# A change to a kernel

A Trainium2 kernel in raw Bass for eight cores. Each change is traced through the code before it is run; then its result is given, and at the end why.

## The inputs

The reference program's inputs, by name, type and shape, before any split over the cores:

~~~text
x: float32 [32, 512, 512]
cond_1024: float32 [32, 512]
mask_BxS_bk0: bool [32, 512]
L0_cond_ada_w: float32 [512, 1536]
L0_cond_ada_b: float32 [1536]
L0_cond_ssm_w1: float32 [512, 512]
L0_cond_ssm_b1: float32 [512]
L0_cond_ssm_w2: float32 [512, 512]
L0_cond_ssm_b2: float32 [512]
L0_cond_bwd_w1: float32 [512, 512]
L0_cond_bwd_b1: float32 [512]
L0_cond_bwd_w2: float32 [512, 512]
L0_cond_bwd_b2: float32 [512]
L0_cond_ffada_w: float32 [512, 1536]
L0_cond_ffada_b: float32 [1536]
L0_cond_ff_w1: float32 [512, 1024]
L0_cond_ff_b1: float32 [1024]
L0_cond_ff_w2: float32 [1024, 512]
L0_cond_ff_b2: float32 [512]
~~~

## The kernel

This version passes the check below. Parts that the changes do not touch are left out, as marked.

~~~python
from contextlib import ExitStack
import concourse.bass as bass
from concourse import mybir
F32 = mybir.dt.float32
BF16 = mybir.dt.bfloat16
F32R = mybir.dt.float32r
U32 = mybir.dt.uint32
I32 = mybir.dt.int32
ALU = mybir.AluOpType
ACT = mybir.ActivationFunctionType
AX = mybir.AxisListType
CORES = 8
P = 128
EPS = 1e-6
# ... lines 15 to 21 stand in the diff
    K = D // P
    J = 4
    W = J * P
    N = C // J
    LAST = N - 1
    PER = P // B
    HID = ff_w1.shape[1]
    M = HID // P
    HALF = M // 2
    G = 3
    SLOTS = G * P
    GROUP = [min(P, CAP - P * g) for g in range(G)]
    RING = 3
    NOT_MASKED = float(4 * T)
    TURN_AFTER = [2, 3, 4, 5]
    LATE_TURN_AFTER = [3, 4, 5, 6]
# ... lines 38 to 40 left out
    with ctx:
        def sb(name, shape, dt=F32):
            return ctx.enter_context(nc.sbuf_tensor(name, shape, dt))
        def sem(name):
            return ctx.enter_context(nc.semaphore(name))
# ... lines 46 to 50 left out
        y_hi, y_lo = sb("y_hi", [P, K, W], F32R), sb("y_lo", [P, K, W], F32R)
        whole = sb("whole", [P, 2, W])
        xhat = sb("xhat", [P, J, D])
# ... lines 54 to 56 left out
        scale_a, shift_a, gate_a, b2_a = [table_a[:, i, :] for i in range(4)]
        gate_b, gate_b2 = [table_b[:, i, :] for i in range(2)]
        scaleT, shiftT = sb("scaleT", [P, K, B]), sb("shiftT", [P, K, B])
# ... lines 60 to 71 left out
        upto, before, ones = halves[:, 0:P], halves[:, P:2 * P], halves[:, 2 * P:3 * P]
# ... lines 73 to 75 left out
        stat_all = sb("stat_all", [P, P, 2, J])
# ... lines 77 to 80 left out
        mask_u8 = sb("mask_u8", [P, C], mask.dtype)
# ... lines 82 to 92 left out
        stats, mean_var = sb("stats", [P, J, 6]), sb("mean_var", [P, J, 2])
        var_eps, minus_half = sb("var_eps", [P, J]), sb("minus_half", [P, J])
        stat = sb("stat", [P, 2, J])
        rstd = stat[:, 1, :]
        ps_o = [ctx.enter_context(nc.psum_tensor(f"ps_o{j}", [P, 512], F32)) for j in range(J)]
        ps_h = [ctx.enter_context(nc.psum_tensor(f"ps_h{i}", [P, 512], F32)) for i in range(2)]
        ps_x = [ctx.enter_context(nc.psum_tensor(f"ps_x{i}", [P, 512], F32)) for i in range(2)]
# ... lines 100 to 102 left out
        stat_d = nc.dram_tensor("stat_rows", [P, 2 * J], F32).ap()
# ... lines 104 to 106 left out
        mask_in, cond_in, rows_in, columns_in, b2_in, ff_b2_in = (
            sem("mask_in"), sem("cond_in"), sem("rows_in"), sem("columns_in"), sem("b2_in"), sem("ff_b2_in"))
# ... lines 109 to 114 left out
        xa_in, norm_stored = sem("xa_in"), sem("norm_stored")
# ... lines 116 to 122 left out
        first_done, kept, mods_done, tables_ready, gate_b2_ready, b2_summed = (
            sem("first_done"), sem("kept"), sem("mods_done"), sem("tables_ready"), sem("gate_b2_ready"),
# ... lines 125 to 127 left out
        ring_hi_ready, ring_lo_ready, ring_used = sem("ring_hi_ready"), sem("ring_lo_ready"), sem("ring_used")
        dve_step, waited = sem("dve_step"), sem("waited")
        mask_ready, totals_ps, totals_ready, ranks_ps, col_hot_ready, found_ps, tok_ready = (
            sem("mask_ready"), sem("totals_ps"), sem("totals_ready"), sem("ranks_ps"), sem("col_hot_ready"),
            sem("found_ps"), sem("tok_ready"))
        counts_ready, over_ready, over_zeroed, over_gated = (
            sem("counts_ready"), sem("over_ready"), sem("over_zeroed"), sem("over_gated"))
        again, again_raw, again_hi, again_lo, again_in, again_stored = (
# ... lines 136 to 143 stand in the diff
        class Pipe:
            def __init__(self, tag):
                self.stats_done = sem(f"{tag}_stats_done")
                self.mean_done = sem(f"{tag}_mean_done")
                self.var_ready = sem(f"{tag}_var_ready")
                self.rstd_ready = sem(f"{tag}_rstd_ready")
                self.scaled = sem(f"{tag}_scaled")
                self.xhat_ready = sem(f"{tag}_xhat_ready")
                self.x_turned = sem(f"{tag}_x_turned")
                self.shifted = sem(f"{tag}_shifted")
                self.y_hi_ready = sem(f"{tag}_y_hi_ready")
                self.y_lo_ready = sem(f"{tag}_y_lo_ready")
# ... lines 156 to 168 left out
        def x_tile(t):
            return x_sb[:, J * (t % 2):J * (t % 2) + J, :]
# ... lines 171 to 173 left out
        def to_all(vec):
            return vec.rearrange("(o d) -> o d", o=1).to_broadcast([P, vec.shape[0]])
        def to_rows(vec):
            return vec.rearrange("(o d) -> o d", o=1).to_broadcast([B, vec.shape[0]])
# ... lines 178 to 192 left out
        xa, xc, over, ssm_rows = raw[:, 2, :, :], raw[:, 2, 0:G, :], raw[:, 3, :, :], raw[:, 0, 0:G, :]
        thirds = [x_tile(1), xhat[:, :, :], raw[:, 0, :, :], raw[:, 1, :, :]]
        tables = [gate_b, scale_a, shift_a, gate_a]
        third_banks = [ps_o[0], ps_o[1], ps_x[0], ps_x[1]]
        @block.sync
        def _(sp):
            sp.dma_start(mask_u8[:, :], mask.rearrange("b s -> (b s)").rearrange("(p c) -> p c", c=C)
# ... lines 200 to 202 left out
            for i in range(4):
                c, k = (1, 0)[i // 2], K // 2 * (i % 2)
                sp.dma_start(early[:, i // 2, k:k + K // 2, :], third(ffada_w, c)[:, k:k + K // 2, :]
                             ).then_inc(early_in[i], DMA)
            def w1_columns(w):
                return w.rearrange("(k p) n -> p k n", p=P)
            def w2_rows(w):
                return w.rearrange("(m p) n -> p m n", p=P)
            for i in range(2):
                sp.dma_start(raw[:, 0, :, 2 * P * i:2 * P * i + 2 * P],
                             w1_columns(ff_w1[:, 2 * P * i:2 * P * i + 2 * P])).then_inc(w1_in[i], DMA)
            sp.dma_start(raw[:, 1, :, :], w1_columns(ff_w1[:, D:HID])).then_inc(w1_in[2], DMA)
            sp.dma_start(raw[:, 2, :, :], w2_rows(ff_w2[0:D, :])).then_inc(w2_in[0], DMA)
# ... lines 216 to 221 stand in the diff
                sp.dma_start(to[0:B, :], to_rows(vec)).then_inc(rows_in, DMA)
            def load_third(i, w, c):
                sp.dma_start(thirds[i], third(w, c)).then_inc(third_in[i], DMA)
            load_third(0, ffada_w, 2)
            sp.wait_ge(b.x_turned, K)
            load_third(1, ada_w, 1)
            sp.wait_ge(w1_lo_ready, HALF)
            load_third(2, ada_w, 0)
            sp.wait_ge(w1_lo_ready, M)
            load_third(3, ada_w, 2)
            sp.dma_start(b2_a, to_all(ssm_b2)).then_inc(b2_in, DMA)
            sp.dma_start(gate_b2, to_all(bwd_b2)).then_inc(b2_in, DMA)
# ... lines 234 to 239 stand in the diff
            sp.wait_ge(b2_summed, 1)
            sp.dma_start(gate_b2, to_all(ff_b2)).then_inc(ff_b2_in, DMA)
            sp.wait_ge(parts_done, 5)
# ... lines 243 to 267 stand in the diff
            sp.wait_ge(out_stored[1], DMA)
            load_x(3)
            for g in range(G):
                sp.wait_ge(a.out_ready, g + 1)
                sp.dma_start(ssm_d[P * g:P * g + GROUP[g], :], ssm_rows[0:GROUP[g], g, :]).then_inc(rows_stored, DMA)
            masked = outside(sp)
            store_out(2)
            for j in range(J - 1):
                sp.wait_ge(b.out_ready, J * LAST + j + 1)
                sp.dma_start(out_cols[:, J * LAST + j, :], x_tile(LAST)[:, j, :]).then_inc(out_stored[LAST], DMA)
            for i, (_, part) in enumerate(last_halves):
                sp.wait_ge(b.out_ready, C + i)
                sp.dma_start(out_cols[:, C - 1, part], x_tile(LAST)[:, J - 1, part]).then_inc(out_stored[LAST], DMA)
# ... lines 281 to 283 left out
            with sp.If(masked > CAP):
                all_stored()
                sp.sem_inc(again, 1)
                for r, (first, second) in enumerate((((ssm_w1, bwd_w1), (ssm_w2, bwd_w2)),
                                                     ((ff_w1[:, 0:D], ff_w1[:, D:HID]),
                                                      (ff_w2[0:D, :], ff_w2[D:HID, :])))):
# ... lines 290 to 295 left out
                    for t in range(N):
# ... lines 297 to 300 left out
                        sp.dma_start(x_tile(0), of[:, J * t:J * t + J, :]).then_inc(again_in, DMA)
                        sp.wait_ge(g_.out_ready, J * s + J)
                        to = out_cols if r else mid_cols
                        sp.dma_start(to[:, J * t:J * t + J, :], x_tile(0)).then_inc(again_stored, DMA)
# ... lines 305 to 307 left out
        def _(pool):
# ... lines 309 to 322 left out
            def power(pipe, t):
                for i, (first, end) in enumerate(((0, J - 1), (J - 1, J))):
                    pool.wait_ge(pipe.var_ready, 2 * t + i + 1)
                    nc.gpsimd.tensor_tensor(out=rstd[:, first:end], in0=var_eps[:, first:end],
                                            in1=minus_half[:, first:end], op=ALU.pow).then_inc(pipe.rstd_ready, 1)
            power(b, 0)
            for m in range(M):
                pool.wait_ge(w1_hi_ready, m + 1)
                nc.gpsimd.tensor_tensor(w1_cut(w1_lo, m), raw_w1(m), w1_cut(w1_hi, m).bitcast(F32), ALU.subtract
                                        ).then_inc(w1_lo_ready, 1)
            for m in range(M):
                pool.wait_ge(w2_hi_ready, m + 1)
                nc.gpsimd.tensor_tensor(w2_lo[:, m, :], raw_w2(m), w2_hi[:, m, :].bitcast(F32), ALU.subtract
                                        ).then_inc(w2_lo_ready, 1)
            pool.wait_ge(b2_in, 2 * DMA)
# ... lines 338 to 343 stand in the diff
            for g in range(G):
                nc.gpsimd.indirect_dma_start(
                    out=xc[0:GROUP[g], g, :], out_offset=None, in_=norm_d,
                    in_offset=bass.IndirectOffsetOnAxis(ap=tok_no[0:GROUP[g], g:g + 1], axis=0)
                ).then_inc(xc_in[g], DMA)
            power(b, 2)
            for i in range(2 * M):
                pool.wait_ge(ring_hi_ready, i + 1)
                if i < M:
                    to, cut = ring_w1(ring_lo, i), ring_w1(ring_hi, i)
                else:
                    to, cut = ring_lo[:, i % RING, :], ring_hi[:, i % RING, :]
                nc.gpsimd.tensor_tensor(to, ring_raw(i), cut.bitcast(F32), ALU.subtract).then_inc(ring_lo_ready, 1)
# ... lines 357 to 371 left out
        def _(act):
# ... lines 373 to 376 left out
            with nc.allow_non_contiguous_dma(reason="rows of 512 bytes"):
                for vec in (ff_b1, ssm_b1, bwd_b1, ffada_b[D:2 * D], ffada_b[0:D]):
# ... lines 379 to 384 left out
            def cut(to, of):
                return nc.scalar.activation(to, of, ACT.Copy)
            def cut_w1(m):
                cut(w1_cut(w1_hi, m), raw_w1(m)).then_inc(w1_hi_ready, 1)
            def cut_w2(m):
                act.wait_ge(w2_in[m // HALF], DMA)
                cut(w2_hi[:, m, :], raw_w2(m)).then_inc(w2_hi_ready, 1)
            def cut_input(pipe, ready, t, banks=(0, 1, 0, 1), of=ps_x, width=W, chunks=range(K)):
                for k in chunks:
                    act.wait_ge(ready, K * t + k + 1)
                    cut(y_hi[:, k, 0:width], of[banks[k]][:, 0:width]).then_inc(pipe.y_hi_ready, 1)
# ... lines 396 to 406 left out
            for i in range(2):
                act.wait_ge(parts_done, i + 1)
                for part in (slice(0, D // 2), slice(D // 2, D)):
                    cut(whole[:, i, part], ps_x[i][:, part]).then_inc(parts_ready, 1)
            act.wait_ge(w1_in[0], DMA)
            cut_w1(0)
            cut_input(b, b.shifted, 0, range(K), ps_o, W, (0,))
            cut_w1(1)
            cut_input(b, b.shifted, 0, range(K), ps_o, W, range(1, K))
# ... lines 416 to 423 left out
                        cut_w1(HALF + i)
                    elif i < HALF + M:
                        cut_w2(i - HALF)
            cut_hidden(b, 0, b1_b, ACT.Gelu_apprx_tanh, W, cut_weights)
            for i in range(4):
                act.wait_ge(mods_done, i + 1)
                if tables[i] is scale_a:
                    last = nc.scalar.activation(tables[i], third_banks[i][:, :], ACT.Identity, bias=one[:, 0:1])
# ... lines 432 to 438 stand in the diff
                act.wait_ge(ssm_in[i // HALF], DMA)
                if i < RING:
                    act.wait_ge(tok_ready, 1)
                elif i - RING < M:
                    act.wait_ge(a.h_summed, i - RING + 1)
                else:
                    act.wait_ge(ring_used, i - RING - M + 1)
                to = ring_w1(ring_hi, i) if i < M else ring_hi[:, i % RING, :]
                cut(to, ring_raw(i)).then_inc(ring_hi_ready, 1)
            for i in range(RING):
                cut_ring(i)
            cut_input(a, a.x_turned, 0, (0, 1, 0, 1), ps_x, CAP)
# ... lines 451 to 455 left out
            for k in range(K):
                act.wait_ge(b.shifted, K * 2 + k + 1)
                cut(y_hi[:, k, :], xhat[:, k, :]).then_inc(b.y_hi_ready, 1)
# ... lines 459 to 461 left out
            act.wait_ge(b.y_lo_ready, 3 * K)
            for f in range(K // 2):
                cut(xhat[:, f, 0:CAP], ps_o[f][:, 0:CAP]).then_inc(so_copied, 1)
            for t in (2, 3):
                cut_hidden(b, t, b1_b, ACT.Gelu_apprx_tanh)
                if t < LAST:
                    cut_input(b, b.shifted, t + 1)
            masked = outside(act)
            with act.If(masked > CAP):
                act.wait_ge(again, 1)
                for r in range(2):
# ... lines 473 to 475 left out
                    for m in range(M):
                        cut(w1_cut(w1_hi, m), raw_w1(m)).then_inc(again_hi, 1)
                    for m in range(M):
                        cut(w2_hi[:, m, :], raw_w2(m)).then_inc(again_hi, 1)
                    for t in range(N):
                        if r:
                            cut_input(g_, g_.shifted, t)
                        else:
                            cut_input(g_, g_.x_turned, t)
# ... lines 485 to 487 left out
        def _(dve):
# ... lines 489 to 495 left out
            def measure(pipe, t, tokens, arrived=None):
                def variance(first, end):
                    dve.wait_ge(pipe.mean_done, J * t + end)
                    nc.vector.tensor_scalar(var_eps[:, first:end], mean_var[:, first:end, 1], EPS, None, ALU.add
                                            ).then_inc(pipe.var_ready, 1)
                for j in range(J + 1):
                    if j < J:
                        if arrived:
                            dve.wait_ge(arrived[j], DMA)
                        nc.vector.bn_stats(stats[:, j, :], tokens[:, j, :]).then_inc(pipe.stats_done, 1)
                    if j:
                        dve.wait_ge(pipe.stats_done, J * t + j)
                        nc.vector.bn_aggr(mean_var[:, j - 1, :], stats[:, j - 1, :]).then_inc(pipe.mean_done, 1)
                    if j == J - 1:
                        variance(0, j)
                    if j == J:
                        variance(j - 1, j)
            def scale(pipe, t, tokens, to, by, columns=range(J)):
                dve.wait_ge(pipe.mean_done, J * t + J)
                for j in columns:
                    nc.vector.scalar_tensor_tensor(out=to[:, j, :], in0=tokens[:, j, :], scalar=mean_var[:, j, 0:1],
                                                   in1=by, op0=ALU.subtract, op1=ALU.mult).then_inc(pipe.scaled, 1)
            def normal(pipe, t, to, plus):
                for j in range(J):
                    dve.wait_ge(pipe.rstd_ready, 2 * t + 1 + (j == J - 1))
                    dve.wait_ge(pipe.scaled, J * t + j + 1)
                    nc.vector.scalar_tensor_tensor(out=to[:, j, :], in0=to[:, j, :], scalar=rstd[:, j:j + 1],
                                                   in1=plus, op0=ALU.mult, op1=ALU.add).then_inc(pipe.xhat_ready, 1)
            def centre(pipe, t, tokens):
                dve.wait_ge(pipe.mean_done, J * t + J)
                for j in range(J):
                    dve.wait_ge(pipe.rstd_ready, 2 * t + 1 + (j == J - 1))
                    nc.vector.tensor_scalar(xhat[:, j, :], tokens[:, j, :], mean_var[:, j, 0:1], rstd[:, j:j + 1],
                                            ALU.subtract, ALU.mult).then_inc(pipe.xhat_ready, 1)
            def with_stat(i, op):
                whole_tile = xhat[:, :, :].rearrange("n k (j p) -> n k j p", j=J)
                by = stat_all[:, :, i:i + 1, :].rearrange("n p o j -> n o j p").to_broadcast([P, K, J, P])
                return nc.vector.tensor_tensor(whole_tile, whole_tile, by, op)
            def by_token(bank):
                return bank[:, :].rearrange("p (j b q) -> p j b q", j=J, b=B)
            def to_tokens(table):
                return table.rearrange("p (o b u) -> p o b u", o=1, u=1).to_broadcast([P, J, B, PER])
            def modulate(pipe, t, k, bank, by, turned):
                dve.wait_ge(pipe.x_turned, K * turned + k + 1)
                nc.vector.tensor_tensor(by_token(bank), by_token(bank), to_tokens(by), ALU.mult).then_inc(pipe.scaled, 1)
            def add_shift(pipe, t, k, bank, plus):
                dve.wait_ge(pipe.scaled, K * t + k + 1)
                nc.vector.tensor_tensor(by_token(bank), by_token(bank), to_tokens(plus), ALU.add).then_inc(pipe.shifted, 1)
            def chunk_input(pipe, t, k, turned):
                modulate(pipe, t, k, ps_x[k % 2], scaleT[:, k, :], turned)
                add_shift(pipe, t, k, ps_x[k % 2], shiftT[:, k, :])
            def low_input(pipe, t, banks=(0, 1, 0, 1), of=ps_x, width=W, chunks=range(K)):
                for k in chunks:
                    dve.wait_ge(pipe.y_hi_ready, K * t + k + 1)
# ... lines 550 to 555 stand in the diff
                    nc.vector.tensor_tensor(h_lo[:, m, 0:width], whole[:, m % 2, 0:width],
                                            h_hi[:, m, 0:width].bitcast(F32), ALU.subtract
                                            ).then_inc(pipe.h_lo_ready, 1)
                    between(m)
            def find_1():
                dve.wait_ge(mask_in, DMA)
                dve.wait_ge(consts_set, 5)
                nc.vector.tensor_copy(mask_bf[:, :], mask_u8[:, :]).then_inc(mask_ready, 1)
                link(nc.vector.tensor_copy(mask_f[:, :], mask_u8[:, :]))
                nc.vector.tensor_scalar(unmasked[:, :], mask_f[:, C - J:C], -NOT_MASKED, NOT_MASKED, ALU.mult, ALU.add)
# ... lines 566 to 570 left out
            def find_2():
# ... lines 572 to 576 left out
                nc.vector.scalar_tensor_tensor(out=counts[0:1, 0:1], in0=other_count[:, :], scalar=float(T),
                                               in1=last_count[:, :], op0=ALU.mult, op1=ALU.add
                                               ).then_inc(counts_ready, 1)
            def find_3():
# ... lines 581 to 584 left out
                nc.vector.tensor_tensor(edges[:, 0:1], edges[:, 1:2], col_total[:, :], ALU.subtract)
                link(nc.vector.tensor_scalar(in_col, slot_no, edges[:, 1:2], None, ALU.is_lt))
                nc.vector.scalar_tensor_tensor(out=col_hot, in0=slot_no, scalar=edges[:, 0:1], in1=in_col,
                                               op0=ALU.is_ge, op1=ALU.mult).then_inc(col_hot_ready, 1)
                nc.vector.tensor_tensor(over_no[:, :], ps_h[1][:, 3 * P:3 * P + J], unmasked[:, :], ALU.add
                                        ).then_inc(over_ready, 1)
            def find_4():
# ... lines 592 to 594 left out
                link(nc.vector.tensor_tensor(upto_slot, found[:, :, 0:P - 1], slots.to_broadcast([P, G, P - 1]),
                                             ALU.is_le))
                link(nc.vector.tensor_reduce(place[:, :], upto_slot, AX.X, ALU.add))
                nc.vector.scalar_tensor_tensor(out=tok_no[:, :], in0=place[:, :], scalar=float(J),
                                               in1=found[:, :, P - 1], op0=ALU.mult, op1=ALU.add
# ... lines 600 to 608 left out
            measure(b, 0, x_tile(0), [x0_in[j // 2] for j in range(J)])
            centre(b, 0, x_tile(0))
# ... lines 611 to 615 left out
            def keep(i, table, bank, bias, plus, first, end):
                dve.wait_ge(first_done, i + 1)
                bias = bias[:, first:end].rearrange("p (k o) -> p k o", o=1).to_broadcast([P, end - first, B])
# ... lines 619 to 623 left out
            keep(0, scaleT, ps_o[K - 1], scale_col, 1.0, 0, K)
            for k in range(K - 1):
                modulate(b, 0, k, ps_o[k], scaleT[:, k, :], 0)
            keep(1, shiftT, ps_h[1], shift_col, 0.0, 0, 1)
            add_shift(b, 0, 0, ps_o[0], shiftT[:, 0, :])
            keep(2, shiftT, ps_x[1], shift_col, 0.0, 1, K)
            add_shift(b, 0, 1, ps_o[1], shiftT[:, 1, :])
            modulate(b, 0, K - 1, ps_o[K - 1], scaleT[:, K - 1, :], 0)
            for k in range(2, K):
                add_shift(b, 0, k, ps_o[k], shiftT[:, k, :])
            low_input(b, 0, range(K), ps_o)
            def between_0(m):
                if m == 1:
                    find_4()
                if m == 2:
                    dve.wait_ge(pick_ready, 1)
                    nc.vector.tensor_copy(spread[:, :].rearrange("p (b q) -> p b q", q=PER),
                                          pick[:, :].rearrange("p (b o) -> p b o", o=1).to_broadcast([P, B, PER])
                                          ).then_inc(spread_ready, 1)
            def based(t):
                nc.vector.tensor_tensor(x_tile(t), x_tile(t), table_b[:, 1:2, :].to_broadcast([P, J, D]), ALU.add
                                        ).then_inc(b.biased, 1)
            def gate_sub(t, j, summed, part=slice(0, D)):
                nc.vector.tensor_tensor(summed, summed, gate_b[:, part], ALU.mult).then_inc(b.gated, 1)
            def add_sub(t, j, summed, part=slice(0, D), more=0):
                dve.wait_ge(b.gated, J * t + j + 1 + more)
                to = x_tile(t)[:, j, part]
# ... lines 651 to 657 left out
                    add_sub(t, j, ps_o[j][:, :])
            low_hidden(b, 0, between_0)
            dve.wait_ge(rows_in, 4 * DMA)
            dve.wait_ge(b.h_lo_ready, M)
            for i in range(4):
                dve.wait_ge(parts_done, 3 + i)
                if i >= 2:
                    dve.wait_ge(mods_done, i - 1)
# ... lines 666 to 689 stand in the diff
            def between_1(m):
                if m == 0:
                    gate_sub(0, 0, ps_o[0][:, :])
                    gate_sub(0, 1, ps_o[1][:, :])
                    add_sub(0, 0, ps_o[0][:, :])
                if m == 1:
                    add_sub(0, 1, ps_o[1][:, :])
                    gate_sub(0, 2, ps_o[2][:, :])
                    gate_sub(0, 3, ps_o[3][:, :])
                if m == 2:
                    add_sub(0, 2, ps_o[2][:, :])
                    add_sub(0, 3, ps_o[3][:, :])
            low_hidden(b, 1, between_1)
# ... lines 703 to 722 stand in the diff
                if m in GATE_AFTER:
                    gate_sub(1, GATE_AFTER.index(m), ps_o[GATE_AFTER.index(m)][:, :])
# ... lines 725 to 733 stand in the diff
                nc.vector.tensor_copy(xhat[:, f, 0:CAP], ps_o[f][:, 0:CAP]).then_inc(so_copied, 1)
            def ssm_row(g):
                n = GROUP[g]
                dve.wait_ge(so_turned, g + 1)
                nc.vector.tensor_tensor(ssm_rows[0:n, g, :], ps_o[g][0:n, :], b2_a[0:n, :], ALU.add
                                        ).then_inc(a.out_ready, 1)
            def gate_over(j):
                dve.wait_ge(over_in[j], DMA)
                nc.vector.tensor_tensor(over[:, j, :], over[:, j, :], gate_a, ALU.mult).then_inc(over_gated, 1)
            def add_over(j):
                dve.wait_ge(over_gated, j + 1)
                to = x_tile(3)[:, j, :]
                nc.vector.tensor_tensor(to, to, over[:, j, :], ALU.add).then_inc(x3_fixed, 1)
            def between_2(m):
# ... lines 748 to 759 left out
                if m == 6:
                    gate_over(3)
                    add_over(2)
                    add_over(3)
                if m == 7:
                    dve.wait_ge(x3_fixed, J)
                    measure(b, 3, x_tile(3))
            low_hidden(b, 2, between_2)
# ... lines 768 to 774 stand in the diff
            based(3)
            dve.wait_ge(b.biased, N)
            for j in range(J - 1):
                dve.wait_ge(b.o_summed, N + j)
                gate_sub(LAST, j, ps_o[j][:, :])
                add_sub(LAST, j, ps_o[j][:, :])
            for i, (bank, part) in enumerate(last_halves):
                dve.wait_ge(b.o_summed, N + J - 1 + i)
# ... lines 783 to 785 left out
            with dve.If(masked > CAP):
                dve.wait_ge(again, 1)
                for r in range(2):
                    for m in range(M):
                        dve.wait_ge(again_hi, 2 * M * r + m + 1)
                        nc.vector.tensor_tensor(w1_cut(w1_lo, m), raw_w1(m), w1_cut(w1_hi, m).bitcast(F32),
                                                ALU.subtract).then_inc(again_lo, 1)
                    for m in range(M):
                        dve.wait_ge(again_hi, 2 * M * r + M + m + 1)
                        nc.vector.tensor_tensor(w2_lo[:, m, :], raw_w2(m), w2_hi[:, m, :].bitcast(F32),
                                                ALU.subtract).then_inc(again_lo, 1)
                    for t in range(N):
                        s = N * r + t
                        tokens = x_tile(0)
                        dve.wait_ge(again_in, DMA * (s + 1))
                        measure(g_, s, tokens)
                        if r:
                            centre(g_, s, tokens)
                        else:
                            scale(g_, s, tokens, xhat, scale_a)
                            normal(g_, s, xhat, shift_a)
                        for k in range(K):
                            if r:
                                chunk_input(g_, s, k, s)
                            low_input(g_, s, chunks=(k,))
                        low_hidden(g_, s)
                        if r:
                            nc.vector.tensor_tensor(tokens, tokens, table_b[:, 1:2, :].to_broadcast([P, J, D]), ALU.add
# ... lines 814 to 816 left out
                        for j in range(J):
                            if r:
                                nc.vector.tensor_tensor(ps_o[j][:, :], ps_o[j][:, :], gate_b, ALU.mult
                                                        ).then_inc(g_.gated, 1)
                                dve.wait_ge(g_.gated, J * s + j + 1)
                                nc.vector.tensor_tensor(tokens[:, j, :], ps_o[j][:, :], tokens[:, j, :], ALU.add
                                                        ).then_inc(g_.out_ready, 1)
                            else:
# ... lines 825 to 827 left out
                                nc.vector.tensor_tensor(ps_o[j][:, :], ps_o[j][:, :], gate_a, ALU.mult
                                                        ).then_inc(g_.gated, 1)
                                dve.wait_ge(g_.gated, J * s + j + 1)
                                nc.vector.scalar_tensor_tensor(
                                    out=tokens[:, j, :], in0=ps_o[j][:, :], scalar=mask_f[:, J * t + j:J * t + j + 1],
                                    in1=tokens[:, j, :], op0=ALU.mult, op1=ALU.add).then_inc(g_.out_ready, 1)
                dve.wait_ge(again_in, DMA)
        @block.tensor
        def _(pe):
# ... lines 837 to 857 left out
            def strips(to, of, arrived, meanwhile=0):
# ... lines 859 to 865 left out
                last.then_inc(parts_done, 1)
# ... lines 867 to 871 left out
            def turn_first(k):
                for j in range(J):
                    last = nc.tensor.transpose(ps_o[k][:, P * j:P * j + P], xhat[:, j, P * k:P * k + P], ident)
                last.then_inc(b.x_turned, 1)
# ... lines 876 to 900 left out
            def turn_chunk(pipe, t, k, turned):
                if k == 0:
                    pe.wait_ge(pipe.xhat_ready, J * turned + J)
                if k >= 2:
                    pe.wait_ge(pipe.y_lo_ready, K * t + k - 1)
                for j in range(J):
                    last = nc.tensor.transpose(ps_x[k % 2][:, P * j:P * j + P], xhat[:, j, P * k:P * k + P], ident)
                last.then_inc(pipe.x_turned, 1)
            def turn_slots(k):
                if k >= 2:
                    pe.wait_ge(a.y_lo_ready, k - 1)
# ... lines 912 to 917 left out
                last.then_inc(a.x_turned, 1)
            def first_steps():
                def product(m, k, w, y, **ends):
                    return nc.tensor.matmul(ps_h[m][:, :], w[:, k, P * m:P * m + P], y[:, k, :], **ends)
                for k in range(K):
                    pe.wait_ge(b.y_hi_ready, k + 1)
                    if k == 0:
                        pe.wait_ge(w1_hi_ready, 1)
                    product(0, k, w1_hi, y_hi, start=(k == 0), stop=False)
                    if k == 0:
                        pe.wait_ge(w1_lo_ready, 1)
                    product(0, k, w1_lo, y_hi, start=False, stop=False)
# ... lines 930 to 932 left out
                    product(1, k, w1_hi, y_hi, start=(k == 0), stop=False)
                pe.wait_ge(w1_lo_ready, 2)
                for k in range(K):
                    product(1, k, w1_lo, y_hi, start=False, stop=False)
                for m in range(2):
                    for k in range(K):
                        pe.wait_ge(b.y_lo_ready, k + 1)
# ... lines 940 to 942 left out
            def layer1(pipe, s, between=lambda m: None, steps=range(M)):
                for m in steps:
# ... lines 945 to 949 left out
                    for k in range(K):
                        if m == 0:
                            pe.wait_ge(pipe.y_hi_ready, K * s + k + 1)
                        nc.tensor.matmul(to, w1_hi[:, k, part], y_hi[:, k, :], start=(k == 0), stop=False)
                        nc.tensor.matmul(to, w1_lo[:, k, part], y_hi[:, k, :], start=False, stop=False)
                    for k in range(K):
                        if m == 0:
                            pe.wait_ge(pipe.y_lo_ready, K * s + k + 1)
# ... lines 958 to 965 left out
            def layer2(pipe, s, turn, turn_after=TURN_AFTER):
                for m in range(M):
                    if pipe is b and s == 0:
                        pe.wait_ge(w2_lo_ready, m + 1)
                    pe.wait_ge(pipe.h_lo_ready, M * s + m + 1)
                    for j in range(J):
                        last = add_products(j, m, ps_o[j][:, :])
                    if m == M - 1:
                        last.then_inc(pipe.o_summed, 1)
                    if m in turn_after:
                        turn(turn_after.index(m))
# ... lines 977 to 991 left out
                spread_parts(i, third_banks[i][:, :]).then_inc(mods_done, 1)
            later_strips(0)
            later_strips(1)
            pe.wait_ge(tok_ready, 1)
            later_strips(2)
            later_table(0)
            later_strips(3)
            later_table(1)
# ... lines 1000 to 1011 stand in the diff
                if m >= 2:
                    pe.wait_ge(a.h_hi_ready, m - 1)
                pe.wait_ge(ring_lo_ready, m + 1)
                cut_hi, cut_lo = ring_w1(ring_hi, m), ring_w1(ring_lo, m)
                for k in range(K):
                    if m == 0:
                        pe.wait_ge(a.y_lo_ready, k + 1)
                    to, hi, lo = ps_h[m % 2][:, 0:CAP], y_hi[:, k, 0:CAP], y_lo[:, k, 0:CAP]
# ... lines 1020 to 1036 left out
                last.then_inc(a.o_summed if m == M - 1 else ring_used, 1)
            def turn_ssm(m):
                if m == 0:
                    pe.wait_ge(so_copied, K)
                    for g in range(G):
                        n = GROUP[g]
                        for f in range(K):
                            last = nc.tensor.transpose(ps_o[g][0:n, P * f:P * f + P], xhat[:, f, P * g:P * g + n],
                                                       ident)
# ... lines 1046 to 1052 stand in the diff
                for m in range(M):
                    if j == 0:
                        pe.wait_ge(b.h_lo_ready, M * LAST + m + 1)
                    last = add_products(j, m, ps_o[j][:, :])
                last.then_inc(b.o_summed, 1)
            for bank, part in last_halves:
                for m in range(M):
                    last = add_products(J - 1, m, bank, part)
                last.then_inc(b.o_summed, 1)
            masked = outside(pe)
            with pe.If(masked > CAP):
                pe.wait_ge(again, 1)
                for s in range(2 * N):
                    for k in range(K):
                        turn_chunk(g_, s, k, s)
# ... lines 1068 to 1071 left out
                    layer2(g_, s, lambda k: None)
                pe.wait_ge(again_lo, 2 * M)
WEIGHTS = ['L0_cond_ada_w', 'L0_cond_ada_b', 'L0_cond_ssm_w1', 'L0_cond_ssm_b1', 'L0_cond_ssm_w2', 'L0_cond_ssm_b2',
           'L0_cond_bwd_w1', 'L0_cond_bwd_b1', 'L0_cond_bwd_w2', 'L0_cond_bwd_b2', 'L0_cond_ffada_w',
           'L0_cond_ffada_b', 'L0_cond_ff_w1', 'L0_cond_ff_b1', 'L0_cond_ff_w2', 'L0_cond_ff_b2']
def kernel(**inputs):
    import numpy as np
    import concourse.bacc as bacc
    from concourse.bass_utils import run_bass_kernel_spmd
    x, mask = np.asarray(inputs['x']), np.asarray(inputs['mask_BxS_bk0'])
    rows, length, features = x.shape
    own = length // CORES
    per = P // rows
# ... lines 1085 to 1100 stand in the diff
    done = run_bass_kernel_spmd(nc, maps, core_ids=list(range(CORES)))
    out = np.empty((rows, length, features), dtype=np.float32)
    for core in range(CORES):
        for b in range(rows):
            out[b, (core + b) % CORES + CORES * order] = done.results[core]["out_0"][b]
    return out
~~~

## The check

Each version is built for the chip and then run in the instruction-level simulator with its race detector on. The run must end, and the outputs must be finite and agree with the reference within bounds. A version can fail by a data race, a semaphore race, a deadlock, NaN or inf, wrong values, a read of memory that it has not written, or a refusal by the build. The simulator fills memory that was never written with NaN and refuses most reads of bytes that still belong to an earlier tile. The race detector takes semaphore waits and drains, with what follows from them, as order. Queue order serves between TensorE's matmuls and transposes, except in the row-tile case below; on another engine it does not order a compute instruction's write after an earlier compute instruction's read, whatever the distance. It also counts as data races, when nothing orders them, two engines on one PSUM bank and 32-partition quadrant, reads included; two matmuls from different row tiles of one tiling mode into one bank and quadrant; and two Pool instructions in which different Q7 cores both read or both write the same 16 partitions, the cores being counted from each operand's start partition. A wait on an engine's compute instruction covers its earlier compute instructions. Most reads of SBUF or PSUM bytes last written under another tensor's name are refused, padding included.

## Change 1, to the kernel above

~~~diff
--- before.py
+++ after.py
@@ -15,7 +15,7 @@
 DMA = 16
 CAP = 288
 def build(nc, x, cond, mask, ada_w, ada_b, ssm_w1, ssm_b1, ssm_w2, ssm_b2, bwd_w1, bwd_b1, bwd_w2, bwd_b2,
-          ffada_w, ffada_b, ff_w1, ff_b1, ff_w2, ff_b2, x2_by_feature, out):
+          ffada_w, ffada_b, ff_w1, ff_b1, ff_w2, ff_b2, x_by_feature, out):
     B, S, D = x.shape
     T = B * S
     C = T // P
@@ -136,8 +136,8 @@
             sem("again"), sem("again_raw"), sem("again_hi"), sem("again_lo"), sem("again_in"), sem("again_stored"))
         x3_fixed = sem("x3_fixed")
         so_copied, so_turned = sem("so_copied"), sem("so_turned")
-        x2_turned_in, stat_stored, stat_in = sem("x2_turned_in"), sem("stat_stored"), sem("stat_in")
-        x2_centred, x2_normal = sem("x2_centred"), sem("x2_normal")
+        turned_in, stat_stored, stat_in = sem("turned_in"), sem("stat_stored"), sem("stat_in")
+        centred, normalised = sem("centred"), sem("normalised")
         mean_copied = sem("mean_copied")
         pick_ready, spread_ready, parts_done, parts_ready = (
             sem("pick_ready"), sem("spread_ready"), sem("parts_done"), sem("parts_ready"))
@@ -216,6 +216,14 @@
             sp.dma_start(raw[:, 3, :, :], w2_rows(ff_w2[D:HID, :])).then_inc(w2_in[1], DMA)
             def load_x(t):
                 sp.dma_start(x_tile(t), x_cols[:, J * t:J * t + J, :]).then_inc(x_in[t - 1], DMA)
+            def stats_to_all(turn, n):
+                sp.wait_ge(mean_copied, n)
+                sp.wait_ge(b.rstd_ready, 2 * turn)
+                sp.dma_start(stat_d, stat[:, :, :].rearrange("p i j -> p (i j)")).then_inc(stat_stored, DMA)
+                sp.wait_ge(stat_stored, n * DMA)
+                sp.dma_start(stat_all[:, :, :, :].rearrange("n p i j -> n (p i j)"),
+                             stat_d.rearrange("(o p) q -> o (p q)", o=1).to_broadcast([P, P * 2 * J])
+                             ).then_inc(stat_in, DMA)
             sp.wait_ge(zeroed, 2)
             for to, vec in ((gate_b, ffada_b[2 * D:3 * D]), (scale_a, ada_b[D:2 * D]), (shift_a, ada_b[0:D]),
                             (gate_a, ada_b[2 * D:3 * D])):
@@ -234,6 +242,8 @@
             sp.wait_ge(w2_lo_ready, HALF)
             sp.wait_ge(parts_done, 3)
             load_x(1)
+            sp.wait_ge(parts_done, 4)
+            sp.dma_start(xhat[:, :, :], x_by_feature[0]).then_inc(turned_in, DMA)
             sp.dma_start(xa, x_cols[:, J * LAST:J * LAST + J, :]).then_inc(xa_in, DMA)
             sp.wait_ge(w2_lo_ready, M)
             sp.dma_start(raw[:, 3, :, :], w1_columns(ssm_w1)).then_inc(ssm_in[0], DMA)
@@ -243,25 +253,19 @@
             sp.dma_start(raw[:, 0, :, :], w1_columns(bwd_w1)).then_inc(ssm_in[1], DMA)
             sp.wait_ge(parts_done, 6)
             sp.dma_start(raw[:, 1, :, :], w2_rows(ssm_w2)).then_inc(ssm_in[2], DMA)
+            stats_to_all(2, 1)
             sp.wait_ge(a.xhat_ready, J)
             sp.dma_start(norm_d.rearrange("(p j) d -> p j d", j=J), xa).then_inc(norm_stored, DMA)
             def store_out(t):
                 sp.wait_ge(b.out_ready, J * t + J)
                 sp.dma_start(out_cols[:, J * t:J * t + J, :], x_tile(t)).then_inc(out_stored[t], DMA)
-            def stats_to_all(t, n):
-                sp.wait_ge(mean_copied, n)
-                sp.wait_ge(b.rstd_ready, 2 * t)
-                sp.dma_start(stat_d, stat[:, :, :].rearrange("p i j -> p (i j)")).then_inc(stat_stored, DMA)
-                sp.wait_ge(stat_stored, n * DMA)
-                sp.dma_start(stat_all[:, :, :, :].rearrange("n p i j -> n (p i j)"),
-                             stat_d.rearrange("(o p) q -> o (p q)", o=1).to_broadcast([P, P * 2 * J])
-                             ).then_inc(stat_in, DMA)
-            sp.wait_ge(b.x_turned, 2 * K)
-            sp.dma_start(xhat[:, :, :], x2_by_feature).then_inc(x2_turned_in, DMA)
+            sp.wait_ge(b.y_lo_ready, 2 * K)
+            sp.dma_start(xhat[:, :, :], x_by_feature[1]).then_inc(turned_in, DMA)
             store_out(0)
             sp.wait_ge(out_stored[0], DMA)
             load_x(2)
-            stats_to_all(3, 1)
+            sp.wait_ge(stat_in, DMA)
+            stats_to_all(3, 2)
             sp.wait_ge(a.x_turned, K)
             sp.dma_start(raw[:, 2, :, :], w2_rows(bwd_w2)).then_inc(ssm_in[3], DMA)
             store_out(1)
@@ -338,6 +342,7 @@
             pool.wait_ge(mods_done, 1)
             nc.gpsimd.tensor_tensor(b2_a, b2_a, gate_b2, ALU.add).then_inc(b2_summed, 1)
             power(b, 1)
+            pool.wait_ge(stat_stored, DMA)
             power(a, 0)
             wait_alone(pool, tok_ready, 1)
             wait_alone(pool, norm_stored, DMA)
@@ -432,7 +437,9 @@
                 else:
                     last = cut(tables[i], third_banks[i][:, :])
                 last.then_inc(tables_ready, 1)
-            cut_input(b, b.shifted, 1)
+            for k in range(K):
+                act.wait_ge(b.shifted, K + k + 1)
+                cut(y_hi[:, k, :], xhat[:, k, :]).then_inc(b.y_hi_ready, 1)
             cut_hidden(b, 1, b1_b, ACT.Gelu_apprx_tanh)
             load_table(ACT.Gelu)
             def cut_ring(i):
@@ -550,6 +557,17 @@
                     nc.vector.tensor_tensor(y_lo[:, k, 0:width], of[banks[k]][:, 0:width],
                                             y_hi[:, k, 0:width].bitcast(F32), ALU.subtract
                                             ).then_inc(pipe.y_lo_ready, 1)
+            def mean_aside(n):
+                dve.wait_ge(b.mean_done, n * J)
+                nc.vector.tensor_copy(stat[:, 0, :], mean_var[:, :, 0]).then_inc(mean_copied, 1)
+            def scale_chunks(t):
+                for k in range(K):
+                    chunk = by_token(xhat[:, k, :])
+                    nc.vector.tensor_tensor(chunk, chunk, to_tokens(scaleT[:, k, :]), ALU.mult).then_inc(b.scaled, 1)
+            def shift_chunks(t):
+                for k in range(K):
+                    add_shift(b, t, k, xhat[:, k, :], shiftT[:, k, :])
+                low_input(b, t, range(K), [xhat[:, k, :] for k in range(K)])
             def low_hidden(pipe, s, between=lambda m: None, width=W):
                 for m in range(M):
                     dve.wait_ge(pipe.h_hi_ready, M * s + m + 1)
@@ -666,24 +684,25 @@
                 add_parts(i, third_banks[i], tables[i])
             dve.wait_ge(x_in[0], DMA)
             measure(b, 1, x_tile(1))
-            centre(b, 1, x_tile(1))
-            dve.wait_ge(xa_in, DMA)
-            measure(a, 0, xa)
+            mean_aside(2)
+            dve.wait_ge(ff_b2_in, DMA)
             dve.wait_ge(tables_ready, 4)
-            chunk_input(b, 1, 0, 1)
-            scale(a, 0, xa, xa, scale_a, (0, 1))
-            low_input(b, 1, chunks=(0,))
-            chunk_input(b, 1, 1, 1)
-            scale(a, 0, xa, xa, scale_a, (2, 3))
-            low_input(b, 1, chunks=(1,))
-            dve.wait_ge(ff_b2_in, DMA)
             nc.vector.tensor_tensor(gate_b2, gate_b2, gate_b, ALU.mult).then_inc(gate_b2_ready, 1)
-            chunk_input(b, 1, 2, 1)
             dve.wait_ge(gate_b2_ready, 1)
             based(0)
-            low_input(b, 1, chunks=(2,))
-            chunk_input(b, 1, 3, 1)
-            low_input(b, 1, chunks=(3,))
+            dve.wait_ge(xa_in, DMA)
+            dve.wait_ge(b.rstd_ready, 4)
+            measure(a, 0, xa)
+            dve.wait_ge(turned_in, DMA)
+            dve.wait_ge(stat_in, DMA)
+            with_stat(0, ALU.subtract).then_inc(centred, 1)
+            scale(a, 0, xa, xa, scale_a, (0, 1))
+            dve.wait_ge(centred, 1)
+            with_stat(1, ALU.mult).then_inc(normalised, 1)
+            scale(a, 0, xa, xa, scale_a, (2, 3))
+            dve.wait_ge(normalised, 1)
+            scale_chunks(1)
+            shift_chunks(1)
             normal(a, 0, xa, shift_a)
             dve.wait_ge(b.biased, 1)
             dve.wait_ge(b.o_summed, 1)
@@ -703,20 +722,17 @@
             based(1)
             dve.wait_ge(x_in[1], DMA)
             measure(b, 2, x_tile(2))
-            dve.wait_ge(b.mean_done, 3 * J)
-            nc.vector.tensor_copy(stat[:, 0, :], mean_var[:, :, 0]).then_inc(mean_copied, 1)
+            mean_aside(3)
             low_input(a, 0, (0, 1, 0, 1), ps_x, CAP, (0, 1))
-            dve.wait_ge(x2_turned_in, DMA)
-            dve.wait_ge(stat_in, DMA)
-            with_stat(0, ALU.subtract).then_inc(x2_centred, 1)
+            dve.wait_ge(turned_in, 2 * DMA)
+            dve.wait_ge(stat_in, 2 * DMA)
+            with_stat(0, ALU.subtract).then_inc(centred, 1)
             low_input(a, 0, (0, 1, 0, 1), ps_x, CAP, (2,))
-            dve.wait_ge(x2_centred, 1)
-            with_stat(1, ALU.mult).then_inc(x2_normal, 1)
+            dve.wait_ge(centred, 2)
+            with_stat(1, ALU.mult).then_inc(normalised, 1)
             low_input(a, 0, (0, 1, 0, 1), ps_x, CAP, (3,))
-            dve.wait_ge(x2_normal, 1)
-            for k in range(K):
-                nc.vector.tensor_tensor(by_token(xhat[:, k, :]), by_token(xhat[:, k, :]), to_tokens(scaleT[:, k, :]),
-                                        ALU.mult).then_inc(b.scaled, 1)
+            dve.wait_ge(normalised, 2)
+            scale_chunks(2)
             dve.wait_ge(b.biased, 2)
             dve.wait_ge(b.o_summed, 2)
             def between_a(m):
@@ -725,9 +741,7 @@
                 if m in ADD_AFTER:
                     add_sub(1, ADD_AFTER.index(m), ps_o[ADD_AFTER.index(m)][:, :])
             low_hidden(a, 0, between_a, CAP)
-            for k in range(K):
-                add_shift(b, 2, k, xhat[:, k, :], shiftT[:, k, :])
-            low_input(b, 2, range(K), [xhat[:, k, :] for k in range(K)])
+            shift_chunks(2)
             dve.wait_ge(a.o_summed, 1)
             dve.wait_ge(b.y_lo_ready, 3 * K)
             for f in range(K // 2, K):
@@ -768,7 +782,7 @@
             centre(b, 3, x_tile(3))
             based(2)
             for k in range(K):
-                chunk_input(b, 3, k, 2)
+                chunk_input(b, 3, k, 1)
                 low_input(b, 3, chunks=(k,))
             gate_tile(2)
             low_hidden(b, 3)
@@ -1000,12 +1014,9 @@
             later_table(2)
             later_table(3)
             pe.wait_ge(tables_ready, 2)
-            def turn_after_tables(k):
-                if k == 0:
-                    pe.wait_ge(tables_ready, 4)
-                turn_chunk(b, 1, k, 1)
-            layer2(b, 0, turn_after_tables, LATE_TURN_AFTER)
+            layer2(b, 0, None, ())
             layer1(b, 1)
+            pe.wait_ge(tables_ready, 4)
             pe.wait_ge(b.out_ready, J)
             layer2(b, 1, turn_slots)
             for m in range(M):
@@ -1046,7 +1057,7 @@
                         last.then_inc(so_turned, 1)
             layer1(b, 2, turn_ssm)
             pe.wait_ge(a.out_ready, G)
-            layer2(b, 2, lambda k: turn_chunk(b, 3, k, 2), LATE_TURN_AFTER)
+            layer2(b, 2, lambda k: turn_chunk(b, 3, k, 1), LATE_TURN_AFTER)
             layer1(b, 3)
             pe.wait_ge(b.out_ready, J * LAST)
             for j in range(J - 1):
@@ -1085,16 +1096,16 @@
     order = np.arange(own).reshape(own // per, per).T.reshape(-1)
     def share(array, core):
         return np.ascontiguousarray(np.stack([array[b, (core + b) % CORES::CORES][order] for b in range(rows)]))
-    def third_by_feature(tokens):
-        tile = tokens.reshape(P, -1, features)[:, 8:12, :]
-        return np.ascontiguousarray(tile.transpose(2, 1, 0).reshape(features // P, P, -1).transpose(1, 0, 2))
+    def by_feature(tokens):
+        tiles = [tokens.reshape(P, -1, features)[:, 4 * t:4 * t + 4, :].transpose(2, 1, 0) for t in (1, 2)]
+        return np.ascontiguousarray(np.stack([tile.reshape(features // P, P, -1).transpose(1, 0, 2) for tile in tiles]))
     same = {name: np.ascontiguousarray(np.asarray(inputs[name])) for name in ['cond_1024'] + WEIGHTS}
     maps = [dict(same, x=share(x, core), mask=share(mask, core)) for core in range(CORES)]
     for m in maps:
-        m['x2_by_feature'] = third_by_feature(m['x'])
+        m['x_by_feature'] = by_feature(m['x'])
     nc = bacc.Bacc("TRN2", target_bir_lowering=False, num_devices=CORES)
     args = [nc.dram_tensor(f"in_{name}", maps[0][name].shape, mybir.dt.from_np(maps[0][name].dtype),
-                           kind="ExternalInput").ap() for name in ['x', 'cond_1024', 'mask'] + WEIGHTS + ['x2_by_feature']]
+                           kind="ExternalInput").ap() for name in ['x', 'cond_1024', 'mask'] + WEIGHTS + ['x_by_feature']]
     args.append(nc.dram_tensor("out_0", (rows, length // CORES, features), F32, kind="ExternalOutput").ap())
     build(nc, *args)
     maps = [{f"in_{name}": array for name, array in m.items()} for m in maps]
~~~

### Trace

1. Hunks in order.
- `build` takes `x_by_feature`. Semaphores become `turned_in`, `centred`, `normalised`.
- SP: `stats_to_all(turn, n)` moves up. New first DMA of `xhat` after `parts_done` 4, `stats_to_all(2, 1)` for tile 1, second `xhat` DMA behind `b.y_lo_ready`, then `stat_in` and `stats_to_all(3, 2)`.
- Pool: `stat_stored` wait between `power(b, 1)` and `power(a, 0)`.
- ACT: tile 1's `y_hi` is cut from `xhat`, not `ps_x`.
- DVE: helpers `mean_aside`, `scale_chunks`, `shift_chunks`. Tile 1 follows tile 2's route, with reordered `measure(a, 0)`, `gate_b2` and `based(0)`. Tile 2 thresholds rise; tile 3 uses `turned` 1.
- PE: `layer2(b, 0, None, ())`, `tables_ready` 4 after `layer1(b, 1)`, tile 3 `turned` 1.
- Host: stacks tiles 1 and 2.

2. Shapes. `tokens.reshape(P, -1, features)[:, 4 * t:4 * t + 4, :].transpose(2, 1, 0)` is [512, 4, 128]. The reshape gives [4, 128, 512] and the transpose [128, 4, 512], stacked to [2, 128, 4, 512]. `x_by_feature[0]` holds t=1, columns 4:8, which is what `load_x(1)` puts into `x_tile(1)`; `[1]` holds 8:12 as before. Column j*128+p matches `with_stat`'s "n o j p". Values agree.

3. Does the first `xhat` DMA overwrite live data? `thirds[1]` is `xhat`, loaded after `b.x_turned` K, so tile 0's transposes have read it. The early parts are `parts_done` 1 and 2, `later_strips(0)` is 3 and `later_strips(1)` is 4. SP already frees `x_tile(1)` = `thirds[0]` at 3 and `raw[:, 0]` = `thirds[2]` at 5, so 4 is the count for `thirds[1]`. The body of `strips` is left out, but the numbering fits. `centre(b, 1)`, the other writer of `xhat`, is gone.

4. Tile 1 statistics. `measure(b, 1)` brings `b.mean_done` to 8; `mean_aside(2)` waits 8, writes `stat[:, 0, :]`, and `mean_copied` = 1. SP waits `mean_copied` 1 and `b.rstd_ready` 4, which `power(b, 1)` ends at. All eight columns of `stat` are therefore written before the DMA reads them. `stat_stored` 16 precedes the read of `stat_d`, and `stat_in` 16 precedes `with_stat(0)`.

5. Can `power(a, 0)` overwrite `rstd` while the DMA reads it? Pool has `pool.wait_ge(stat_stored, DMA)` in front of it. By the Trainium skill's DMA page, the full increment means the data landed, so the source was read. Closed.

6. `mean_var` and `stats` on DVE. `mean_aside(2)` reads `mean_var`, then `measure(a, 0)` writes it. The queue does not order that write after the read. However, `dve.wait_ge(gate_b2_ready, 1)` waits on a DVE instruction issued after `mean_aside(2)`, and such a wait covers earlier ones. `stats` was last read by `bn_aggr`, covered by `mean_done` 8.

7. `var_eps`: with `centre(b, 1)` removed, what holds `measure(a, 0)` until Pool has read tile 1's values? `dve.wait_ge(b.rstd_ready, 4)` stands directly before it. Closed.

8. Tile 1 chain on DVE. `turned_in` 16 and `stat_in` 16 precede `with_stat(0)`; `centred` 1 precedes `with_stat(1)`; `normalised` 1 precedes `scale_chunks(1)`. `b.scaled` was 4 after tile 0 and reaches 8; `add_shift` waits 5 to 8. `b.shifted` goes 5 to 8 and ACT waits `K + k + 1`, the same numbers. `y_hi_ready` 5 to 8 releases `low_input`, which raises `y_lo_ready` to 8. Each DVE read of a shifted chunk follows ACT's wait on that shift.

9. `y_hi` and `y_lo` reuse. Formerly the new input depended on turns inside `layer2(b, 0)`. Can ACT now overwrite `y_hi` while `layer1(b, 0)` reads it? ACT's `cut_hidden(b, 0, ...)` comes first and consumes all eight sums of that layer; its body is left out, but reading a finished hidden bank requires PE's completion. DVE's `low_hidden(b, 0, between_0)` waits `h_hi_ready` 8 before `y_lo` is rewritten. Both follow the last product of layer 1.

10. `xa`. `scale(a, 0, xa, xa, ...)` writes in place after `bn_stats` reads; its `mean_done` wait of 4 covers them. Columns 0,1 then 2,3 give `a.scaled` 1 to 4, as `normal` expects. `based(0)` writes `x_tile(0)` after `gate_b2_ready`, which also covers old DVE reads and the multiply it needs. `gate_b2` is multiplied only after `ff_b2_in` and `tables_ready` 4.

11. Second `xhat` DMA. `y_lo_ready` 8 covers DVE's last read, and each `low_input` follows ACT's cut of its chunk. DVE took `turned_in` 16 before producing that 8, so the next increments cannot serve the earlier wait. The later wait is 32.

12. Second statistics round. `mean_aside(3)` waits `mean_done` 12 and overwrites `stat[:, 0, :]`; DVE has passed `stat_in` 16, which follows `stat_stored` 16. SP waits `stat_in` 16 before rewriting `stat_d`, so the first broadcast has read it. `mean_copied` 2 is issued after tile 1's `with_stat(1)`, so rewriting `stat_all` is ordered too. `rstd_ready` 6 is `power(b, 2)`. DVE's 32 waits precede `measure(b, 3)`, which protects this DMA's source from the next power.

13. PSUM on PE. With `()` as `turn_after`, `m in turn_after` is never true and `None` is never called. `tables_ready` 2 protects `ps_o[0]` and `ps_o[1]`. The next writer of `ps_x` is `turn_slots`, inside `layer2(b, 1, turn_slots)`; `third_banks[2]` and `[3]` are those banks, and `pe.wait_ge(tables_ready, 4)` precedes it. Tile 1 touches no PSUM before layer 1, so no other reader remains.

14. Tile 3. `b.xhat_ready` receives 4 from tile 0 and 4 from `centre(b, 3)`, so `J * 1 + J` = 8 is exact. `x_turned` is 4 after `turn_first`; tile 3 gives 5 to 8 and `modulate` waits `K * 1 + k + 1`. For k=2 and 3, `turn_chunk` waits `y_lo_ready` 13 and 14, with 12 reached after tile 2. No stale increment satisfies any of these. Left-out lines with fixed counts, if any, cannot be judged.

15. Deadlock. SP at `stats_to_all(2, 1)` needs `mean_copied`; before it DVE needs `x_in[0]` and the parts, whose loads are already issued. DVE's next wait is `ff_b2_in`, also issued earlier by SP. Pool's `stat_stored` wait needs SP past `parts_done` 6 and `b2_summed`; Pool supplied `b2_summed` earlier. SP then waits `a.xhat_ready`, which needs `power(a, 0)` and ACT's cuts, neither dependent on later SP loads. PE's `tables_ready` 4 comes from ACT before its tile 1 cuts. No cycle.

16. Operands. The new SBUF tensor operands start at partition 0, the DMA touches SBUF and DRAM only, and no tensor is added in SBUF. The host argument order matches `build`: `x_by_feature` before `out`.

17. No fault was found. The riskiest access is the first `stat` broadcast against Pool's next `rstd` write, closed by `pool.wait_ge(stat_stored, DMA)`; next is `mean_var` reuse, closed by `gate_b2_ready`. The residual doubt is in left-out lines that may hold fixed counts. The forecast is that the version passes.

Verdict before the run: it passes the check (chance of passing: 88 in 100).

### Result

The version passed the check.

## Why change 1 passed

A near version failed with a data race:

~~~text
RaceCondition: Single-core race (core 0)
READ(stat) without proper synchronization with prior op WRITE(stat) which is Pool instruction #34, but this READ is only synchronized with Pool instructions through #33. The current op is SDMA packets on HWDGE queue of SP (qSPDynamicHW) engines 0,1,2,3,4,5,6,7,8,9,10,11,12,13,14,15 (#29 on engine 0).
Prior Instruction I-253 :  PL TensorTensor wait:S[b_var_ready]>=3 out=[dt.float32@stat_set+4:[[8, 128], [1, 3]]] in=[dt.float32@var_eps_set:[[4, 128], [1, 3]], dt.float32@minus_half_set:[[4, 128], [1, 3]]] op=AluOpType.pow  update:S[b_rstd_ready]++1
[cut]
~~~

From that version to this one:

~~~diff
--- before.py
+++ after.py
@@ -254,5 +254,5 @@
             sp.wait_ge(parts_done, 6)
             sp.dma_start(raw[:, 1, :, :], w2_rows(ssm_w2)).then_inc(ssm_in[2], DMA)
-            stats_to_all(1, 1)
+            stats_to_all(2, 1)
             sp.wait_ge(a.xhat_ready, J)
             sp.dma_start(norm_d.rearrange("(p j) d -> p j d", j=J), xa).then_inc(norm_stored, DMA)
~~~

The easiest place to break was the store of `stat` to `stat_d` for tile 1. `power` writes `rstd`, which is `stat[:, 1, :]`, in two Pool instructions per tile, so `b.rstd_ready` gains 2 each time: 2 after `power(b, 0)`, 4 after `power(b, 1)`. `stats_to_all(turn, n)` waits `2 * turn`, so its argument must be the number of tiles finished. `stats_to_all(2, 1)` waits for 4 and covers both instructions.

The near version called `stats_to_all(1, 1)` and waited for 2, which `power(b, 0)` alone supplies. Its message names Pool `pow` waiting `b_var_ready>=3`, the first instruction of `power(b, 1)` (2·1+0+1), writing `stat` at +4 with three columns, against the SP queue's read. The wait on `mean_copied`, which DVE raises after writing the means, does not cover Pool's `pow` for tile 1. The message names only the buffer and queue, but the store to `stat_d` is the only printed SP DMA that reads `stat`, and its second call waits for 6, so the read is the first store.

On the other side, `pool.wait_ge(stat_stored, DMA)` keeps `power(a, 0)` from overwriting `rstd` during that store. The deciding rule is the check's: a DMA read must be ordered after the write by a wait or an explicit drain that covers the write, or by what follows from them. The counts come from the code, and the unordered pair from the message.

On a chip. No chip run of this version is shown, and a pass in the simulator leaves that open.

The trace in hindsight. The forecast was right. Step 4 decided it: `b.rstd_ready` 4 is the end of `power(b, 1)`, so with `mean_copied` 1 all eight columns of `stat` are written; the near version's wait for 2 is exactly what fails. Step 5 closed the opposite side with `stat_stored`. Step 3 leaned on the left-out body of `strips`, and step 9 on the left-out part of `cut_hidden`; the pass settles both for the simulator, as it does step 14's doubt about fixed counts in those unseen lines that the run executed.

To carry over. When a helper that waits on a multiple of a cumulative semaphore is called for an earlier tile, recount the threshold from every increment already made, and check that the last write of each part of the DMA's source lies under it or under another wait.
